# A change to a kernel

A Trainium2 kernel in raw Bass. Each change is traced through the code before it is run; then its result is given, and at the end why.

## The inputs

From the reference program:

~~~python
kernel_name = 'mk_xattn_seq_d4_seqx_r4_6c9fbd'
~~~

The reference program's inputs, by name, type and shape:

~~~text
x: float32 [16, 128, 512]
ctx_2048: float32 [16, 128, 512]
mask_1x1xSxS2_fc1: float32 [1, 1, 128, 128]
mask_Bx1xSxS2_ff1: float32 [16, 1, 128, 128]
mask_Bx1xSxS2_ff0: float32 [16, 1, 128, 128]
mask_BxS2_ik0: int32 [16, 128]
L0_xattn_ln1_s: float32 [512]
L0_xattn_ln1_b: float32 [512]
L0_xattn_w_qkv: float32 [512, 1536]
L0_xattn_b_qkv: float32 [1536]
L0_xattn_w_ao: float32 [512, 512]
L0_xattn_b_ao: float32 [512]
L0_xattn_ln2_s: float32 [512]
L0_xattn_ln2_b: float32 [512]
L0_xattn_w_q: float32 [512, 512]
L0_xattn_b_q: float32 [512]
L0_xattn_w_kv: float32 [512, 1024]
L0_xattn_b_kv: float32 [1024]
L0_xattn_w_co: float32 [512, 512]
L0_xattn_b_co: float32 [512]
L0_xattn_ln3_s: float32 [512]
L0_xattn_ln3_b: float32 [512]
L0_xattn_w1: float32 [512, 2048]
L0_xattn_b1: float32 [2048]
L0_xattn_w2: float32 [2048, 512]
L0_xattn_b2: float32 [512]
L1_xattn_Wq: float32 [512, 512]
L1_xattn_bq: float32 [512]
L1_xattn_Wk: float32 [512, 128]
L1_xattn_bk: float32 [128]
L1_xattn_Wv: float32 [512, 128]
L1_xattn_bv: float32 [128]
L1_xattn_Wo: float32 [512, 512]
L1_xattn_bo: float32 [512]
L1_xattn_gamma: float32 [512]
L1_xattn_beta: float32 [512]
L2_xattn_ln1_w: float32 [512]
L2_xattn_ln1_b: float32 [512]
L2_xattn_ln2_w: float32 [512]
L2_xattn_ln2_b: float32 [512]
L2_xattn_maa_x: float32 [512]
L2_xattn_maa_w1: float32 [512, 160]
L2_xattn_maa_w2: float32 [5, 32, 512]
L2_xattn_maa_stack: float32 [1, 5, 512]
L2_xattn_time_decay: float32 [512]
L2_xattn_td_w1: float32 [512, 64]
L2_xattn_td_w2: float32 [64, 512]
L2_xattn_u: float32 [32, 16, 1]
L2_xattn_Wr: float32 [512, 512]
L2_xattn_Wk: float32 [512, 512]
L2_xattn_Wv: float32 [512, 512]
L2_xattn_Wg: float32 [512, 512]
L2_xattn_Wo: float32 [512, 512]
L2_xattn_gn_w: float32 [512]
L2_xattn_gn_b: float32 [512]
L2_xattn_ffn_maa_k: float32 [512]
L2_xattn_ffn_maa_r: float32 [512]
L2_xattn_Wfk: float32 [512, 512]
L2_xattn_Wfr: float32 [512, 512]
L2_xattn_Wfv: float32 [512, 512]
L3_xattn_q_w: float32 [512, 512]
L3_xattn_q_b: float32 [512]
L3_xattn_kv_w: float32 [512, 1024]
L3_xattn_kv_b: float32 [1024]
L3_xattn_out_w: float32 [512, 512]
L3_xattn_out_b: float32 [512]
L3_xattn_postnorm_w: float32 [512]
L3_xattn_mlp_w1: float32 [512, 2048]
L3_xattn_mlp_b1: float32 [2048]
L3_xattn_mlp_w2: float32 [2048, 512]
L3_xattn_mlp_b2: float32 [512]
~~~

## The kernel

This version passes the check below. Parts that the changes do not touch are left out, as marked.

~~~python
from contextlib import ExitStack
import numpy as np
import concourse.bass as bass
from concourse import mybir
F32 = mybir.dt.float32
I32 = mybir.dt.int32
ALU = mybir.AluOpType
ACT = mybir.ActivationFunctionType
AX = mybir.AxisListType
B = 16
T = 128
D = 512
C = D // 128
SL = 2
NIT = B // SL
TT = SL * T
# ... lines 17 to 20 left out
NMIX = 5
DD = 64
# ... lines 23 to 35 stand in the diff
        engine.wait_ge(sem, count)
class Ring:
    def __init__(self, name, sem, banks, items):
        assert len(items) % len(banks) == 0
        self.banks, self.items = banks, {item: n for n, item in enumerate(items)}
# ... lines 41 to 45 left out
    def bank(self, item):
        return self.banks[self.index(item)]
    def full_sem(self, item):
        return self.full[self.index(item)]
    def free_sem(self, item):
        return self.free[self.index(item)]
# ... lines 52 to 57 left out
    def uses_with(self, it, item):
        return it * self.per_bank + self.items[item] // len(self.banks) + 1
    def wait_free(self, engine, it, start=None, read=()):
        need = {}
        for item in read:
# ... lines 63 to 65 left out
        for bank, uses in need.items():
# ... lines 67 to 75 left out
        if item in self.ahead:
# ... lines 77 to 82 left out
    def uses_with(self, it, item):
        return self.uses_before(it, item) + 1
# ... lines 85 to 106 left out
def bcast(ap, shape, axis):
    return ap.unsqueeze(axis).to_broadcast(shape)
def sequences(engine, it):
    return [it * SL + k if isinstance(it, int) else engine.snap(it * SL + k) for k in range(SL)]
def row_stats(nc, dve, rows, stats, touched, sems, it, eps, mean_square=False):
# ... lines 112 to 119 left out
    if mean_square:
        nc.vector.tensor_tensor(stats[:, :, 8:9], stats[:, :, 6:7], stats[:, :, 6:7], ALU.mult).then_inc(var_done, 1)
        dve.wait_ge(var_done, it * 2 + 1)
        nc.vector.scalar_tensor_tensor(stats[:, :, 9:10], stats[:, :, 8:9], eps, stats[:, :, 7:8],
                                       ALU.add, ALU.add).then_inc(var_done, 1)
    else:
        nc.vector.tensor_scalar(stats[:, :, 9:10], stats[:, :, 7:8], eps, None, ALU.add).then_inc(var_done, 2)
def rstd_on_pool(nc, pool, stats, rstd, minus_half, var_done, rstd_done, it):
# ... lines 128 to 134 stand in the diff
    NK = 2 * T if latent else T
    KB = NK // 128
    NH = 32 if grouped else 16
    HD = D // NH
    U = 2 * SL if grouped or latent else SL
    UPS = U // SL
    HU = NH // UPS
    DVE_COPIES, ACT_COPIES = (0, 1), (2, 3)
    PARTS = 2
    HP = HU // PARTS
    scale = cfg["scale"]
    Wq, Wk, Wv, Wo = weights
    ident, minus_half = const["ident"], const["minus_half"]
# ... lines 148 to 164 stand in the diff
        def ps(name, shape):
            return stack.enter_context(nc.psum_tensor(f"{kind}_{name}", shape, F32))
        sem = Semaphores(nc, kind, stack)
        x = sb("x", [128, SL, D])
        xres = sb("xres", [128, SL, D])
        xn = sb("xn", [128, SL, D]) if normed else None
# ... lines 171 to 183 stand in the diff
        S = sb("scores", [128, 2, 16, 128])
        negmax = sb("negmax", [128, 2, HU])
        rowsum = sb("rowsum", [128, SL, NH])
# ... lines 187 to 218 stand in the diff
        block = stack.enter_context(nc.Block())
        @block.sync
        def _(sp):
            def load(it, after=None):
# ... lines 223 to 232 left out
                for k in range(SL):
# ... lines 234 to 249 left out
                    else:
                        sp.dma_start(msk[:, k, :], mask[seq[k]]).then_inc(mask_loaded[k], 16)
            def store(it):
                seq = sequences(sp, it)
                for k in range(SL):
                    if grouped:
                        sp.wait_ge(y_done, it * SL + k + 1)
                    else:
# ... lines 258 to 263 stand in the diff
                load(it + 1, after=it)
                store(it)
            store(NIT - 1)
            sp.wait_ge(stored, 16 * B)
        @block.gpsimd
        def _(pool):
            def norm_scale(it):
                rstd_on_pool(nc, pool, stats, rstd, minus_half, norm_sems[2], rstd_done, it)
# ... lines 272 to 280 stand in the diff
                if kind == "self" and isinstance(it, int) and it == 0:
                    const["rows_load"].wait(pool)
                for k in range(SL):
# ... lines 284 to 286 left out
                    elif not isinstance(it, int) or it > 0:
                        pool.wait_ge(pj.free_sem(("out", k)), pj.uses_with(it - 1, ("out", k)))
                    nc.gpsimd.tensor_tensor(xres[:, k, :], x[:, k, :], row(cfg["bo"]), ALU.add)\
                        .then_inc(xres_done, 1)
                if normed:
                    add_bias(it, 0, 0)
                    if not last:
                        norm_scale(it + 1)
                    for part in range(1, PARTS):
# ... lines 296 to 301 stand in the diff
            if grouped:
                norm_scale(NIT - 1)
        @block.scalar
        def _(act):
# ... lines 306 to 310 left out
            def rows_features(it):
                for k in range(SL):
                    act.wait_ge(pj.full_sem(("x", k)), pj.uses_with(it, ("x", k)))
                    nc.scalar.copy(src_t[:, :, k, NK - T:NK],
                                   pj.bank(("x", k))[:, :].rearrange("p (c t) -> p c t", c=C))\
# ... lines 316 to 350 stand in the diff
                    nc.scalar.copy(PT[:, r, :, :], pt.bank((u, r))[:, :].rearrange("p (i t) -> p i t", i=4))\
                        .then_inc(pt.free_sem((u, r)), 1)
            def body(it, last=False):
                for u in range(U - 1):
# ... lines 355 to 362 stand in the diff
                    queries_keys(it + 1, "q")
                if last:
                    copy_probs(it, U - 2)
                exponentials(it, U - 1)
                if not last:
                    queries_keys(it + 1, "k" if normed else "qk")
# ... lines 369 to 377 stand in the diff
            run_iterations(act, body)
        @block.vector
        def _(dve):
# ... lines 381 to 386 stand in the diff
                row_stats(nc, dve, [x[:, k, :] for k in range(SL)], stats, touched, norm_sems, it, cfg["eps"])
            def norm_apply(it):
                dve.wait_ge(rstd_done, it + 1)
                if not isinstance(it, int) or it > 0:
                    dve.wait_ge(pj.full_sem(("x", 1)), pj.uses_with(it - 1, ("x", 1)))
                for k in range(SL):
                    nc.vector.tensor_scalar(xn[:, k, :], x[:, k, :], stats[:, k, 6:7], rstd[:, k, :],
                                            ALU.subtract, ALU.mult).then_inc(xn_done, 1)
            def rows_features(it):
                for k in range(SL):
                    dve.wait_ge(pj.full_sem(("x", k)), pj.uses_with(it, ("x", k)))
                    for c in range(C):
                        last = nc.vector.tensor_scalar(src_t[:, c, k, :], pj.bank(("x", k))[:, c * 128:c * 128 + 128],
# ... lines 400 to 411 stand in the diff
                row_stats(nc, dve, [xres[:, k, :] for k in range(SL)], stats, touched, norm_sems, it, cfg["eps"])
            def output_norm(it):
                dve.wait_ge(rstd_done, it + 1)
                for k in range(SL):
                    nc.vector.tensor_scalar(xres[:, k, :], xres[:, k, :], stats[:, k, 6:7], rstd[:, k, :],
                                            ALU.subtract, ALU.mult).then_inc(y_steps, 1)
                    dve.wait_ge(y_steps, it * 4 + 2 * k + 1)
                    nc.vector.tensor_tensor(xres[:, k, :], xres[:, k, :], row("g_gamma"), ALU.mult)\
# ... lines 420 to 423 left out
            def body(it, last=False):
                if not grouped:
                    for k in range(SL):
                        dve.wait_ge(mask_loaded[k], it * 16 + 16)
                        if latent:
                            wait_count(dve, scores_read, it * U)
                            nc.vector.tensor_scalar(bias[:, k, 0:T], key_mask[:, k, :], 0.0, -3.0e38,
                                                    ALU.is_equal, ALU.mult).then_inc(bias_done, 1)
                        else:
                            wait_count(dve, bias_added, it * U * PARTS)
                            nc.vector.tensor_scalar(bias[:, k, :], msk[:, k, :], 1.0, 10000.0,
                                                    ALU.subtract, ALU.mult).then_inc(bias_done, 1)
                def values(n):
# ... lines 437 to 446 stand in the diff
                    out, src = S[:, u % 2, :, :], sc[:, :, :].rearrange("p r (i t) -> p (r i) t", i=4)
                    if latent:
                        dve.wait_ge(bias_done, it * 2 + k + 1)
                        out = out.rearrange("p (a kb) t -> p a (kb t)", kb=2)
                        src = sc[:, :, :].rearrange("p r (i t) -> p (r i) t", i=2)
                        nc.vector.scalar_tensor_tensor(out, src, scale, bcast(bias[:, k, :], [128, 8, NK], 1),
                                                       ALU.mult, ALU.add).then_inc(scores_read, 1)
# ... lines 454 to 458 left out
                def row_max(u, parts=range(PARTS)):
                    for part in parts:
                        if normed:
# ... lines 462 to 486 stand in the diff
                        copy_probs(u - 1)
                    scale_and_mask(u)
# ... lines 489 to 502 left out
                    else:
# ... lines 504 to 512 left out
                        if grouped and u == 1 and not first_of_all:
# ... lines 514 to 527 stand in the diff
                    else:
                        nc.vector.tensor_tensor(o[:, k, :], pj.bank(("out", k))[:, :], xres[:, k, :], ALU.add)\
# ... lines 530 to 541 left out
        def _(pe):
# ... lines 543 to 584 left out
            def body(it, last=False):
                def begin(item):
                    wait_count(pe, pj.free_sem(item), pj.uses_before(it, item))
                def project_values():
                    kv = ctx_sb if kind in ("cross", "group") else src_t
                    for n in range(v_items):
                        begin(("v", n))
                        k, kb = n // KB, n % KB
                        for c in range(C):
                            product = nc.tensor.matmul(pj.bank(("v", n))[:, 0:vw], kv[:, c, k, kb * 128:kb * 128 + 128],
                                                    Wv[:, c, :], start=c == 0, stop=c == C - 1)
                        product.then_inc(pj.full_sem(("v", n)), 1)
                def scores(u):
# ... lines 598 to 611 stand in the diff
                                m = i + (4 // KB) * (u % UPS)
                                product = nc.tensor.matmul(sc[:, r, i * NK:(i + 1) * NK],
                                                        q_t[32 * r:32 * r + 32, m, k * T:k * T + T],
                                                        k_t[32 * r:32 * r + 32, m, k * NK:(k + 1) * NK],
                                                        start=True, stop=True)
# ... lines 617 to 626 stand in the diff
                    pe.wait_ge(pt.free_sem((u, r)), pt.uses_with(it, (u, r)))
                    if r == 0:
                        if u % UPS == 0:
                            begin(("pv", k))
                        if u == 0:
# ... lines 632 to 650 stand in the diff
                    own_weights.wait(pe, 3)
                project_values()
                for u in range(U):
# ... lines 654 to 657 left out
                        transpose_probs(u, 1)
# ... lines 659 to 665 stand in the diff
                        project(it + 1)
# ... lines 667 to 683 stand in the diff
                    product.then_inc(pj.full_sem(("out", k)), 1)
# ... lines 685 to 687 left out
def mlp_phase(nc, cfg, const, x_in, x_out, x_res, weights, own_weights, next_weights):
    name, rms = cfg["name"], cfg["rms"]
    W1, W2 = weights
    ident, minus_half, vec, row = const["ident"], const["minus_half"], const["vec"], const["row"]
    with ExitStack() as stack:
        def sb(n, shape):
            return stack.enter_context(nc.sbuf_tensor(f"{name}_{n}", shape, F32))
        sem = Semaphores(nc, name, stack)
# ... lines 696 to 712 left out
        stored = sem("stored")
# ... lines 714 to 781 left out
            def normalise(it):
                for k in range(SL):
                    dve.wait_ge(x_loaded[k], it * 16 + 16)
                row_stats(nc, dve, [x[:, k, :] for k in range(SL)], stats, touched, norm_sems, it, cfg["eps"],
                          mean_square=rms)
                dve.wait_ge(rstd_done, it + 1)
                for k in range(SL):
                    if not isinstance(it, int) or it > 0:
                        dve.wait_ge(px.full_sem(("x", k)), px.uses_with(it - 1, ("x", k)))
                    if rms:
                        nc.vector.tensor_scalar(xn[:, k, :], x[:, k, :], rstd[:, k, :], None, ALU.mult)\
                            .then_inc(xn_done, 1)
                    else:
                        nc.vector.tensor_scalar(xn[:, k, :], x[:, k, :], stats[:, k, 6:7], rstd[:, k, :],
                                                ALU.subtract, ALU.mult).then_inc(xn_done, 1)
# ... lines 797 to 844 left out
def recurrence_phase(nc, const, x_in, x_out, ctx, state_t, weights, own_weights, next_weights):
    W, maa_w1, maa_w2a, maa_w2b, td_w1, td_w2 = weights
    ident, minus_half, vec, row = const["ident"], const["minus_half"], const["vec"], const["row"]
    MIX_AT = {1: 0, 0: 1, 2: 2, 3: 3, 4: 4}
    JH = HS // 2
    UNITS = [(m, jh) for m in range(C) for jh in range(2)]
    NU = len(UNITS)
    with ExitStack() as stack:
        def sb(n, shape, dt=F32):
            return stack.enter_context(nc.sbuf_tensor(f"rec_{n}", shape, dt))
        def ps(n, shape):
            return stack.enter_context(nc.psum_tensor(f"rec_{n}", shape, F32))
        sem = Semaphores(nc, "rec", stack)
# ... lines 858 to 875 left out
        k_t = sb("k_t", [128, SL, C, T])
# ... lines 877 to 882 left out
        A = sb("A", [128, JH, T])
        S = [sb(f"S{i}", [128, JH, T]) for i in range(2)]
# ... lines 885 to 915 left out
        stored = sem("stored")
# ... lines 917 to 1369 left out
            def begin(ring, s, item, read=()):
                ring.wait_free(pe, s.it, (item, s.k), [(other, s.k) for other in read])
            def done(ring, s, item, last):
                last.then_inc(ring.full_sem((item, s.k)), 1)
            def transpose(ring, s, item, src):
                for c in range(C):
                    last = nc.tensor.transpose(ring.bank((item, s.k))[:, c * 128:c * 128 + 128], src(c), ident)
                done(ring, s, item, last)
# ... lines 1378 to 1552 left out
    def __init__(self, sem, name, pairs, late=()):
        self.loads = [(sem(f"weights_{name}{n}"), dst, src, n in late) for n, (dst, src) in enumerate(pairs)]
    def start(self, engine, late=False):
        for loaded, dst, src, is_late in self.loads:
            if is_late == late:
                engine.dma_start(dst, src).then_inc(loaded, 16)
    def wait(self, engine, which=None):
        for loaded, *_ in self.loads if which is None else [self.loads[which]]:
            engine.wait_ge(loaded, 16)
def build(nc, a, out):
    with ExitStack() as stack:
        def sb(name, shape, dt=F32):
            return stack.enter_context(nc.sbuf_tensor(name, shape, dt))
        def sem(name):
            return stack.enter_context(nc.semaphore(name))
        rows_between = [nc.dram_tensor(f"rows_{n}", (B, T, D), F32, kind="Internal").ap() for n in "ABCDEF"]
        offsets, width = {}, 0
# ... lines 1570 to 1572 left out
        vectors = sb("vectors", [128, width])
        rows = sb("rows", [128, len(ROWS), D])
# ... lines 1575 to 1583 stand in the diff
        }
        def view(region, parts):
            at, out = 0, []
# ... lines 1587 to 1596 left out
        A_w = view(region_a, square)
        A_load = WeightLoad(sem, "A", list(zip(A_w, [a[f"A_w{i}"] for i in "qkvo"])), late=range(4))
        C_w, C_load = load("C", region_a, mlp, [a["C_w1"], a["C_w2"]])
# ... lines 1600 to 1602 left out
        E_load = WeightLoad(sem, "E", list(zip(E_w[:10], E_sources)) + [
# ... lines 1604 to 1609 left out
        memset_done = sem("memset_done")
# ... lines 1611 to 1639 stand in the diff
            recurrence_phase(nc, const, rD, rE, a["s0"], a["state_t"],
                             (W, E_w[8], maa_w2a, maa_w2b, E_w[9], td_w2), E_load, F_load)
# ... lines 1642 to 1648 stand in the diff
def layout(i):
    g = {k: np.asarray(v) for k, v in i.items()}
    def w(m):
        return m.reshape(-1, 128, m.shape[1]).transpose(1, 0, 2)
    def cols(v):
        return v.reshape(-1, 128).T
    L0, L1, L2, L3 = (f"L{n}_xattn_" for n in range(4))
    qkv, kv = g[L0 + "w_qkv"], g[L0 + "w_kv"]
    bqkv, bkv = g[L0 + "b_qkv"], g[L0 + "b_kv"]
    pkv, pbkv = g[L3 + "kv_w"], g[L3 + "kv_b"]
# ... lines 1659 to 1679 stand in the diff
        "x": g["x"], "ctx_t": ctx.reshape(B, T, C, 128).transpose(0, 3, 2, 1),
        "state_t": ctx[:, 0:2, :].reshape(B, 2, C, 128).transpose(0, 3, 1, 2),
# ... lines 1682 to 1684 left out
        "vectors": np.concatenate([cols(vec[n]) for n, _ in VECTORS], axis=1),
        "rows": np.concatenate([row[n] for n in ROWS]).reshape(1, -1),
# ... lines 1687 to 1692 stand in the diff
        "D_wq": w(gq), "D_wk": w(g[L1 + "Wk"]), "D_wv": w(g[L1 + "Wv"]), "D_wo": w(g[L1 + "Wo"]),
        "maa_w1": w(g[L2 + "maa_w1"]), "maa_w2": g[L2 + "maa_w2"].reshape(NMIX * DM, D),
        "td_w1": w(g[L2 + "td_w1"]), "td_w2": g[L2 + "td_w2"],
# ... lines 1696 to 1701 stand in the diff
    return {k: np.ascontiguousarray(v) for k, v in a.items()}
# ... lines 1703 to 1713 left out
~~~

## The check

Each version is built for the chip and then run in the instruction-level simulator with its race detector on. The run must end, and the outputs must be finite and agree with the reference within bounds. A version can fail by a data race, a semaphore race, a deadlock, NaN or inf, wrong values, a read of memory that it has not written, or a refusal by the build. The simulator fills memory that was never written with NaN and refuses most reads of bytes that still belong to an earlier tile.

## Change 1, to the kernel above

~~~diff
--- before.py
+++ after.py
@@ -23,13 +23,13 @@
 HS = 16
 NHR = D // HS
 HPT = 128 // HS
-VECTORS = [("ln1_s", 4), ("ln1_b", 4), ("b_q0", 4), ("b_k0", 4), ("b_v0", 4),
-           ("ln2_s", 4), ("ln2_b", 4), ("b_q1", 4), ("b_k1", 4), ("b_v1", 4),
+VECTORS = [("ln1_s", 4), ("ln1_b", 4), ("b_q0", 4), ("b_k0", 4),
+           ("ln2_s", 4), ("ln2_b", 4), ("b_q1", 4), ("b_k1", 4),
            ("ln3_s", 4), ("ln3_b", 4), ("b1", 16),
-           ("g_bq", 4), ("g_bk", 1), ("g_bv", 4),
+           ("g_bq", 4), ("g_bk", 1),
            ("r_ln1_w", 4), ("r_ln1_b", 4), ("r_ln2_w", 4), ("r_ln2_b", 4), ("maa_x", 4),
            ("maa_stack", 20), ("time_decay", 4), ("u", 4), ("ffn_k", 4), ("ffn_r", 4),
-           ("p_bq", 4), ("p_bk", 4), ("p_bv", 4), ("p_norm", 4), ("p_b1", 16)]
+           ("p_bq", 4), ("p_bk", 4), ("p_norm", 4), ("p_b1", 16)]
 ROWS = ["b_ao", "b_co", "b2", "g_bo", "g_gamma", "g_beta", "gn_w", "gn_b", "p_bo", "p_b2"]
 def wait_count(engine, sem, count):
     if not isinstance(count, int) or count > 0:
@@ -128,7 +128,7 @@
     pool.wait_ge(var_done, it * 2 + 2)
     nc.gpsimd.tensor_tensor(rstd[:, :, 0:1], stats[:, :, 9:10], minus_half[:, 0:SL].unsqueeze(2), ALU.pow)\
         .then_inc(rstd_done, 1)
-def attention_phase(nc, cfg, const, x_in, x_out, ctx_t, mask, weights, own_weights, next_weights):
+def attention_phase(nc, cfg, const, x_in, x_out, ctx_t, mask, value_bias, weights, own_weights, next_weights):
     kind = cfg["kind"]
     normed = kind in ("self", "cross")
     grouped, latent = kind == "group", kind == "latent"
@@ -148,17 +148,15 @@
     vec, row = const["vec"], const["row"]
     def early_transposes(u):
         return latent or grouped and u > 0
-    def blocks(u):
-        out = []
-        for r in range(4):
-            for i in range(4):
-                if grouped:
-                    out.append(((4 * (r % 2) + i) * 4 + 2 * (u % 2) + r // 2, 0))
-                elif latent:
-                    out.append((4 * (2 * (u % 2) + i // 2) + r, i % 2))
-                else:
-                    out.append((4 * i + r, 0))
-        return out
+    def slots(b):
+        return [4 * r + b for r in range(4)]
+    def head_slots(j):
+        first = 4 * (j % 4) + KB * (j // 4)
+        return slice(first, first + KB)
+    def sum_column(u, j):
+        if grouped:
+            return (2 * (u % 2) + j // 8) * 8 + 2 * (j % 4) + j // 4 % 2
+        return 8 * (u % UPS) + j if latent else j
     with ExitStack() as stack:
         def sb(name, shape, dt=F32):
             return stack.enter_context(nc.sbuf_tensor(f"{kind}_{name}", shape, dt))
@@ -171,13 +169,14 @@
         stats = sb("stats", [128, SL, 10])
         rstd = sb("rstd", [128, SL, 1])
         touched = sb("touched", [128, 1])
+        v_bias = sb("v_bias", [128, D])
         src_t = sb("src_t", [128, C, SL, NK])
         ctx_sb = sb("ctx_t", [128, C, SL, T]) if kind in ("cross", "group") else None
         q_t = sb("q_t", [128, C, TT])
-        k_t = sb("k_t", [128, 1 if grouped else C, SL * NK])
-        k_diag = sb("k_diag", [128, SL, 8, T]) if grouped else None
+        k_t = sb("k_t", [128, C, SL * NK]) if not grouped else None
+        k_pair = sb("k_pair", [128, SL, 2, T]) if grouped else None
         vw = 128 if grouped else D
-        v = sb("v", [128, SL, KB, vw])
+        v = sb("v", [128, SL, KB, 256 if grouped else D])
         msk = sb("mask", [128, SL, NK]) if not latent else None
         bias = sb("bias", [128, SL, NK]) if not grouped else None
         key_mask = sb("key_mask", [128, SL, T], I32) if latent else None
@@ -187,32 +186,37 @@
         rinv = sb("rinv", [128, SL, NH])
         PT = sb("probs_t", [128, 4, 4, 128])
         o = sb("o", [128, SL, D])
+        ri = sb("ri", [128, D])
+        rinv_by_feature = sb("rinv_by_feature", [128, SL, D])
         o_t = sb("o_t", [128, SL, C, T])
         sc = ps("sc", [128, 4, BANK])
         pj_banks = [ps(f"pj{i}", [128, BANK]) for i in range(2)]
         pt_banks = [ps(f"pt{i}", [128, BANK]) for i in range(2)]
         k_items = v_items = 4 if latent else 2
-        early_ot = [("pv", 0), ("ot", 0)] if U == 4 else []
+        early_ot = [("pv", 0), ("ri", 0)] if U == 4 else []
         pj = AheadRing("pj", sem, pj_banks, before=[("v", n) for n in range(v_items)] + early_ot,
                        ahead=[("x", 0), ("x", 1), ("q", 0), ("q", 1)] + [("k", n) for n in range(k_items)],
-                       after=[(w, k) for w in ("pv", "ot", "out") for k in range(SL) if (w, k) not in early_ot])
+                       after=[item for item in [("pv", 0), ("ri", 0), ("pv", 1), ("ri", 1), ("out", 0), ("out", 1)]
+                              if item not in early_ot])
         pt = Ring("pt", sem, pt_banks, [(u, r) for u in range(U) for r in range(4)])
         x_loaded = [sem(f"x_loaded{k}") for k in range(SL)]
         ctx_loaded = [sem(f"ctx_loaded{k}") for k in range(SL)]
         mask_loaded = [sem(f"mask_loaded{k}") for k in range(SL)]
         stored = sem("stored")
+        v_bias_loaded = sem("v_bias_loaded")
         norm_sems = (sem("stat_done"), sem("aggr_done"), sem("var_done"))
         rstd_done = sem("rstd_done")
         xn_done = sem("xn_done")
         xres_done = sem("xres_done")
         bias_done = sem("bias_done")
-        diag_done = sem("diag_done")
+        padded = sem("padded")
         scores_ready = sem("scores_ready")
         scores_read = sem("scores_read")
         bias_added = sem("bias_added")
         max_done = sem("max_done")
         exp_done = sem("exp_done")
         rinv_done = sem("rinv_done")
+        rinv_spread = sem("rinv_spread")
         y_steps = sem("y_steps")
         y_done = sem("y_done")
         stack.callback(sem.clear)
@@ -258,6 +262,7 @@
                         sp.wait_ge(pj.free_sem(("out", k)), pj.uses_with(it, ("out", k)))
                     sp.dma_start(x_out[seq[k]], o[:, k, :]).then_inc(stored, 16)
             load(0)
+            sp.dma_start(v_bias[:, :], value_bias.to_broadcast([128, D])).then_inc(v_bias_loaded, 16)
             load(1, after=0)
             store(0)
             with sp.Fori(1, NIT - 1) as it:
@@ -272,9 +277,15 @@
             def add_bias(it, u, part):
                 pool.wait_ge(bias_done, it * 2 + u + 1)
                 pool.wait_ge(scores_read, it * U + u + 1)
-                at = slice(part * HP, (part + 1) * HP)
-                nc.gpsimd.tensor_tensor(S[:, u, at, :], S[:, u, at, :], bcast(bias[:, u, :], [128, HP, T], 1),
+                half = S[:, u, :, :].rearrange("p (r h) t -> p r h t", r=4)[:, :, 2 * part:2 * part + 2, :]
+                nc.gpsimd.tensor_tensor(half, half,
+                                        bias[:, u, :].unsqueeze(1).unsqueeze(1).to_broadcast([128, 4, 2, T]),
                                         ALU.add).then_inc(bias_added, 1)
+            def spread_inverse(it, k):
+                pool.wait_ge(rinv_done, it * 2 + k + 1)
+                by_head = bcast(rinv[:, k, :], [128, NH, HD], 2)
+                nc.gpsimd.tensor_tensor(rinv_by_feature[:, k, :].rearrange("p (h d) -> p h d", h=NH),
+                                        by_head, bcast(const["ones"][:, 0:NH], [128, NH, HD], 2), ALU.mult).then_inc(rinv_spread, 1)
             def body(it, last=False):
                 if grouped and not (isinstance(it, int) and it == 0):
                     norm_scale(it - 1)
@@ -296,6 +307,8 @@
                         add_bias(it, 0, part)
                     for part in range(PARTS):
                         add_bias(it, 1, part)
+                for k in range(SL):
+                    spread_inverse(it, k)
             if normed:
                 norm_scale(0)
             run_iterations(pool, body)
@@ -316,35 +329,27 @@
                         .then_inc(pj.free_sem(("x", k)), 1)
             def queries_keys(it, part=("q", "k")):
                 for w, n_items, bias_name in (("q", 2, cfg["bq"]), ("k", k_items, cfg["bk"])):
-                    for n in range(n_items if w in part else 0):
+                    for n in range(n_items if w in part and not (w == "k" and grouped) else 0):
                         act.wait_ge(pj.full_sem((w, n)), pj.uses_with(it, (w, n)))
                         bank = pj.bank((w, n))
-                        if w == "k" and grouped:
-                            last = nc.scalar.activation(k_t[:, 0, n * T:(n + 1) * T], bank[:, 0:T],
-                                                        ACT.Identity, bias=vec(bias_name, 0))
-                        else:
-                            per = 1 if w == "k" and latent else 2
-                            width = TT if w == "q" else SL * NK
-                            dst = q_t if w == "q" else k_t
-                            for i in range(per):
-                                last = nc.scalar.activation(dst[:, n * per + i, :], bank[:, i * width:(i + 1) * width],
-                                                            ACT.Identity, bias=vec(bias_name, n * per + i))
+                        per = 1 if w == "k" and latent else 2
+                        width = TT if w == "q" else SL * NK
+                        dst = q_t if w == "q" else k_t
+                        for i in range(per):
+                            last = nc.scalar.activation(dst[:, n * per + i, :], bank[:, i * width:(i + 1) * width],
+                                                        ACT.Identity, bias=vec(bias_name, n * per + i))
                         last.then_inc(pj.free_sem((w, n)), 1)
             def exponentials(it, u):
                 if u % UPS == 0:
                     wait_count(act, rinv_done, it * 2)
-                for j, h in enumerate([h for h, kb in blocks(u) if kb == 0]):
+                for j in range(HU):
                     if j % HP == 0:
                         act.wait_ge(max_done, (it * U + u) * PARTS + j // HP + 1)
-                    nc.scalar.activation(S[:, u % 2, j * KB:(j + 1) * KB, :], S[:, u % 2, j * KB:(j + 1) * KB, :],
-                                         ACT.Exp, bias=negmax[:, u % 2, j:j + 1],
-                                         accum_out=rowsum[:, u // UPS, h:h + 1]).then_inc(exp_done, 1)
-            def output_features(it, k):
-                act.wait_ge(pj.full_sem(("ot", k)), pj.uses_with(it, ("ot", k)))
-                for c in range(C):
-                    last = nc.scalar.activation(o_t[:, k, c, :], pj.bank(("ot", k))[:, c * 128:c * 128 + 128],
-                                                ACT.Identity, bias=vec(cfg["bv"], c))
-                last.then_inc(pj.free_sem(("ot", k)), 1)
+                    at = head_slots(j)
+                    nc.scalar.activation(S[:, u % 2, at, :], S[:, u % 2, at, :],
+                                         ACT.Exp, bias=negmax[:, u % 2, at.start // KB:at.start // KB + 1],
+                                         accum_out=rowsum[:, u // UPS, sum_column(u, j):sum_column(u, j) + 1])\
+                        .then_inc(exp_done, 1)
             def copy_probs(it, u):
                 for r in ACT_COPIES:
                     act.wait_ge(pt.full_sem((u, r)), pt.uses_with(it, (u, r)))
@@ -355,8 +360,6 @@
                     if not normed and u > 0:
                         copy_probs(it, u - 1)
                     exponentials(it, u)
-                if early_ot:
-                    output_features(it, 0)
                 if not normed and not last:
                     rows_features(it + 1)
                 if normed and not last:
@@ -369,9 +372,6 @@
                 if not last:
                     copy_probs(it, U - 2)
                 copy_probs(it, U - 1)
-                if not early_ot:
-                    output_features(it, 0)
-                output_features(it, 1)
             if not normed:
                 rows_features(0)
             queries_keys(0)
@@ -381,6 +381,10 @@
             if latent:
                 nc.vector.memset(bias[:, :, T:NK], 0.0).then_inc(y_steps, 1)
                 dve.wait_ge(y_steps, 1)
+            if grouped:
+                nc.vector.memset(v[:, :, :, :], 0.0).then_inc(padded, 1)
+                dve.wait_ge(padded, 1)
+            dve.wait_ge(v_bias_loaded, 16)
             def norm_stats(it):
                 for k in range(SL):
                     dve.wait_ge(x_loaded[k], it * 16 + 16)
@@ -400,12 +404,14 @@
                                                        vec(cfg["ln_s"], c), vec(cfg["ln_b"], c), ALU.mult, ALU.add)
                     last.then_inc(pj.free_sem(("x", k)), 1)
             def key_blocks(it):
-                for k in range(SL):
-                    dve.wait_ge(pj.free_sem(("k", k)), pj.uses_with(it, ("k", k)))
-                    wait_count(dve, scores_ready, it * U)
-                    nc.vector.tensor_tensor(k_diag[:, k, :, :], bcast(k_t[:, 0, k * T:k * T + T], [128, 8, T], 1),
-                                            bcast(const["head_mask"], [128, 8, T], 2), ALU.mult)\
-                        .then_inc(diag_done, 1)
+                wait_count(dve, scores_ready, it * U)
+                for k in range(SL):
+                    dve.wait_ge(pj.full_sem(("k", k)), pj.uses_with(it, ("k", k)))
+                    for i in range(2):
+                        last = nc.vector.tensor_scalar(k_pair[:, k, i, :], pj.bank(("k", k))[:, 0:T],
+                                                       vec(cfg["bk"], 0), const["parity"][:, i:i + 1],
+                                                       ALU.add, ALU.mult)
+                    last.then_inc(pj.free_sem(("k", k)), 1)
             def output_stats(it):
                 for k in range(SL):
                     dve.wait_ge(pj.free_sem(("out", k)), pj.uses_with(it, ("out", k)))
@@ -437,10 +443,16 @@
                     dve.wait_ge(pj.full_sem(("v", n)), pj.uses_with(it, ("v", n)))
                     bank = pj.bank(("v", n))
                     if grouped:
-                        dst, src = v[:, n, 0, :], bank[:, 0:128]
+                        for i in range(2):
+                            pairs = "p (a i d) -> p a i d"
+                            last = nc.vector.tensor_tensor(
+                                v[:, n, 0, :].rearrange(pairs, i=2, d=32)[:, :, i, 16 * i:16 * i + 16],
+                                bank[:, 0:128].rearrange(pairs, i=2, d=16)[:, :, i, :],
+                                v_bias[:, 0:128].rearrange(pairs, i=2, d=16)[:, :, i, :], ALU.add)
+                        last.then_inc(pj.free_sem(("v", n)), 1)
                     else:
-                        dst, src = v[:, n // KB, n % KB, :], bank[:, :]
-                    nc.vector.tensor_copy(dst, src).then_inc(pj.free_sem(("v", n)), 1)
+                        nc.vector.tensor_tensor(v[:, n // KB, n % KB, :], bank[:, :], v_bias[:, :], ALU.add)\
+                            .then_inc(pj.free_sem(("v", n)), 1)
                 def scale_and_mask(u):
                     k = u // UPS
                     dve.wait_ge(scores_ready, it * U + u + 1)
@@ -462,25 +474,26 @@
                             dve.wait_ge(bias_added, (it * U + u) * PARTS + part + 1)
                         else:
                             dve.wait_ge(scores_read, it * U + u + 1)
-                        nc.vector.tensor_reduce(out=negmax[:, u % 2, part * HP:(part + 1) * HP],
-                                                in_=S[:, u % 2, part * HP * KB:(part + 1) * HP * KB, :]
-                                                .rearrange("p (h b) t -> p h (b t)", b=KB),
+                        heads = slice(part * HP // 4, (part + 1) * HP // 4)
+                        nc.vector.tensor_reduce(out=negmax[:, u % 2, :].rearrange("p (r h) -> p r h", r=4)[:, :, heads],
+                                                in_=S[:, u % 2, :, :].rearrange("p (r h b) t -> p r h (b t)", r=4, b=KB)
+                                                [:, :, heads, :],
                                                 op=ALU.max, axis=AX.X, negate=True).then_inc(max_done, 1)
                 def copy_probs(u):
                     for r in DVE_COPIES:
                         dve.wait_ge(pt.full_sem((u, r)), pt.uses_with(it, (u, r)))
                         nc.vector.tensor_copy(PT[:, r, :, :], pt.bank((u, r))[:, :].rearrange("p (i t) -> p i t", i=4))\
                             .then_inc(pt.free_sem((u, r)), 1)
-                def normalise(k):
+                def invert_sums(k):
                     dve.wait_ge(exp_done, it * U * HU + (k + 1) * UPS * HU)
                     nc.vector.reciprocal(rinv[:, k, :], rowsum[:, k, :]).then_inc(rinv_done, 1)
-                    dve.wait_ge(rinv_done, it * 2 + k + 1)
+                def normalise(k):
+                    dve.wait_ge(pj.full_sem(("ri", k)), pj.uses_with(it, ("ri", k)))
+                    nc.vector.tensor_copy(ri[:, :], pj.bank(("ri", k))[:, :]).then_inc(pj.free_sem(("ri", k)), 1)
+                    dve.wait_ge(pj.free_sem(("ri", k)), pj.uses_with(it, ("ri", k)))
                     dve.wait_ge(pj.full_sem(("pv", k)), pj.uses_with(it, ("pv", k)))
-                    wait_count(dve, stored, it * 32)
-                    nc.vector.tensor_tensor(o[:, k, :].rearrange("p (h d) -> p h d", h=NH),
-                                            pj.bank(("pv", k))[:, :].rearrange("p (h d) -> p h d", h=NH),
-                                            bcast(rinv[:, k, :], [128, NH, HD], 2), ALU.mult)\
-                        .then_inc(pj.free_sem(("pv", k)), 1)
+                    nc.vector.tensor_tensor(o_t[:, k, :, :].rearrange("p c t -> p (c t)"), pj.bank(("pv", k))[:, :],
+                                            ri[:, :], ALU.mult).then_inc(pj.free_sem(("pv", k)), 1)
                 first_of_all = isinstance(it, int) and it == 0
                 for u in range(U):
                     if u > 0 and early_transposes(u - 1):
@@ -514,14 +527,18 @@
                             output_stats(it - 1)
                             output_norm(it - 1)
                         if u % UPS == 0:
+                            invert_sums(u // UPS - 1)
                             normalise(u // UPS - 1)
+                if grouped and not last:
+                    key_blocks(it + 1)
+                invert_sums(SL - 1)
                 copy_probs(U - 1)
                 normalise(SL - 1)
-                if grouped and not last:
-                    key_blocks(it + 1)
                 for k in range(SL):
                     dve.wait_ge(pj.full_sem(("out", k)), pj.uses_with(it, ("out", k)))
                     dve.wait_ge(xres_done, it * 2 + k + 1)
+                    if not grouped:
+                        wait_count(dve, stored, it * 32)
                     if grouped:
                         nc.vector.tensor_tensor(xres[:, k, :], pj.bank(("out", k))[:, :], xres[:, k, :], ALU.add)\
                             .then_inc(pj.free_sem(("out", k)), 1)
@@ -598,14 +615,13 @@
                     k = u // UPS
                     for item in pj.latest([("q", 0), ("q", 1)] + [("k", i) for i in range(k_items)]):
                         pe.wait_ge(pj.free_sem(item), pj.uses_with(it, item))
-                    if grouped:
-                        pe.wait_ge(diag_done, it * 2 + k + 1)
                     wait_count(pe, scores_read, it * U + u)
                     if grouped:
-                        for r in range(4):
-                            j, half = 2 * (u % 2) + r // 2, r % 2
-                            product = nc.tensor.matmul(sc[:, r, :], q_t[:, j, k * T:k * T + T],
-                                                    k_diag[:, k, 4 * half:4 * half + 4, :], start=True, stop=True)
+                        for i in range(2):
+                            for r in range(4):
+                                product = nc.tensor.matmul(sc[:, r, i * 256:(i + 1) * 256],
+                                                           q_t[32 * r:32 * r + 32, 2 * (u % 2) + i, k * T:k * T + T],
+                                                           k_pair[32 * r:32 * r + 32, k, :, :], start=True, stop=True)
                     else:
                         for i in range(4 // KB):
                             for r in range(4):
@@ -617,10 +633,10 @@
                     product.then_inc(scores_ready, 1)
                 def transpose_probs(u, r):
                     wait_count(pe, pt.free_sem((u, r)), pt.uses_before(it, (u, r)))
-                    pe.wait_ge(exp_done, it * U * HU + u * HU + (r + 1) * HU // 4)
-                    for i in range(4):
+                    pe.wait_ge(exp_done, it * U * HU + u * HU + (4 * (r // 2 + 1) if latent else 4 * (r + 1)))
+                    for i, slot in enumerate(slots(r)):
                         product = nc.tensor.transpose(pt.bank((u, r))[:, i * 128:i * 128 + 128],
-                                                   S[:, u % 2, 4 * r + i, :], ident)
+                                                   S[:, u % 2, slot, :], ident)
                     product.then_inc(pt.full_sem((u, r)), 1)
                 def weigh_values(u, r):
                     k = u // UPS
@@ -632,19 +648,23 @@
                             for item in pj.latest([("v", n) for n in range(v_items)]):
                                 if pj.index(item) != pj.index(("pv", 0)):
                                     pe.wait_ge(pj.free_sem(item), pj.uses_with(it, item))
-                    for i, (h, kb) in enumerate(blocks(u)[4 * r:4 * r + 4]):
-                        f = (h // 4) * HD if grouped else h * HD
-                        product = nc.tensor.matmul(pj.bank(("pv", k))[:, h * HD:(h + 1) * HD], PT[:, r, i, :],
-                                                v[:, k, kb, f:f + HD], start=kb == 0, stop=kb == KB - 1)
+                    first = not (grouped or latent) or r % 2 == 0
+                    final = not (grouped or latent) or r % 2 == 1
+                    chunk = r if normed else 2 * (u % 2) + r // 2
+                    for i in range(4):
+                        f = (2 * i + r % 2) * 32 if grouped else (4 * chunk + i) * 32
+                        product = nc.tensor.matmul(
+                            pj.bank(("pv", k))[32 * i:32 * i + 32, chunk * 128:chunk * 128 + 128],
+                            v[:, k, r % 2 if latent else 0, f:f + 32], PT[:, r, i, :], start=first, stop=final)
                     if u % UPS == UPS - 1 and r == 3:
                         product.then_inc(pj.full_sem(("pv", k)), 1)
-                def transpose_output(k):
-                    begin(("ot", k))
-                    pe.wait_ge(pj.free_sem(("pv", k)), pj.uses_with(it, ("pv", k)))
+                def spread_sums(k):
+                    begin(("ri", k))
+                    pe.wait_ge(rinv_spread, it * 2 + k + 1)
                     for c in range(C):
-                        product = nc.tensor.transpose(pj.bank(("ot", k))[:, c * 128:c * 128 + 128],
-                                                   o[:, k, c * 128:c * 128 + 128], ident)
-                    product.then_inc(pj.full_sem(("ot", k)), 1)
+                        product = nc.tensor.transpose(pj.bank(("ri", k))[:, c * 128:c * 128 + 128],
+                                                      rinv_by_feature[:, k, c * 128:c * 128 + 128], ident)
+                    product.then_inc(pj.full_sem(("ri", k)), 1)
                 scores(0)
                 if isinstance(it, int) and it == 0:
                     own_weights.wait(pe, 2)
@@ -659,7 +679,7 @@
                     if u + 1 < U:
                         scores(u + 1)
                     if u + 2 == U and early_ot:
-                        transpose_output(0)
+                        spread_sums(0)
                         if not last:
                             transpose_rows(it + 1)
                     if u + 2 == U and not last:
@@ -667,17 +687,17 @@
                     if not early_transposes(u):
                         transpose_probs(u, 0)
                         transpose_probs(u, 1)
+                    if normed and u == 1:
+                        spread_sums(0)
                     for r in (2, 3):
                         weigh_values(u, r - 2)
                         transpose_probs(u, r)
                     weigh_values(u, 2)
                     weigh_values(u, 3)
-                if not early_ot:
-                    transpose_output(0)
-                transpose_output(1)
+                spread_sums(1)
                 for k in range(SL):
                     begin(("out", k))
-                    pe.wait_ge(pj.free_sem(("ot", k)), pj.uses_with(it, ("ot", k)))
+                    pe.wait_ge(pj.free_sem(("pv", k)), pj.uses_with(it, ("pv", k)))
                     for c in range(C):
                         product = nc.tensor.matmul(pj.bank(("out", k))[:, :], o_t[:, k, c, :], Wo[:, c, :],
                                                 start=c == 0, stop=c == C - 1)
@@ -1575,9 +1595,11 @@
         ident = sb("ident", [128, 128])
         head_mask = sb("head_mask", [128, HPT])
         minus_half = sb("minus_half", [128, NHR])
+        parity = sb("parity", [128, 2])
+        ones = sb("ones", [128, NHR])
         region_a = sb("region_a", [128, 8 * C * D + C * (NMIX * DM + DD) + 3 * D])
         const = {
-            "ident": ident[:, :], "minus_half": minus_half, "head_mask": head_mask[:, :],
+            "ident": ident[:, :], "minus_half": minus_half, "head_mask": head_mask[:, :], "parity": parity, "ones": ones,
             "vec": lambda name, c: vectors[:, offsets[name] + c:offsets[name] + c + 1],
             "row": lambda name: rows[:, ROWS.index(name), :],
             "sel_dram": a["sel"],
@@ -1611,29 +1633,31 @@
         with nc.Block() as block:
             @block.sync
             def _(sp):
-                pairs = [(vectors[:, :], a["vectors"]), (ident[:, :], a["ident"]), (head_mask[:, :], a["head_mask"])]
+                pairs = [(vectors[:, :], a["vectors"]), (ident[:, :], a["ident"]), (head_mask[:, :], a["head_mask"]),
+                         (parity[:, :], a["parity"])]
                 for dst, src in pairs:
                     sp.dma_start(dst, src).then_inc(setup, 16)
                 sp.wait_ge(setup, 16 * len(pairs))
             @block.gpsimd
             def _(pool):
                 nc.gpsimd.memset(minus_half[:, :], -0.5).then_inc(memset_done, 1)
+                nc.gpsimd.memset(ones[:, :], 1.0).then_inc(memset_done, 1)
         SELF = dict(kind="self", scale=32 ** -0.5, eps=1e-5, ln_s="ln1_s", ln_b="ln1_b", bq="b_q0", bk="b_k0",
-                    bv="b_v0", bo="b_ao")
+                    bo="b_ao")
         CROSS = dict(kind="cross", scale=32 ** -0.5, eps=1e-5, ln_s="ln2_s", ln_b="ln2_b", bq="b_q1", bk="b_k1",
-                     bv="b_v1", bo="b_co")
-        GROUP = dict(kind="group", scale=16 ** -0.5, eps=1e-6, bq="g_bq", bk="g_bk", bv="g_bv", bo="g_bo")
-        LATENT = dict(kind="latent", scale=1.0 / 32, bq="p_bq", bk="p_bk", bv="p_bv", bo="p_bo")
+                     bo="b_co")
+        GROUP = dict(kind="group", scale=16 ** -0.5, eps=1e-6, bq="g_bq", bk="g_bk", bo="g_bo")
+        LATENT = dict(kind="latent", scale=1.0 / 32, bq="p_bq", bk="p_bk", bo="p_bo")
         ctx_t = a["ctx_t"]
         rA, rB, rC, rD, rE, rF = rows_between
         with nc.sbuf_tensor("region_b", [128, 4 * C * D], F32) as region_b:
             B_w, B_load = load("B", region_b, square, [a[f"B_w{i}"] for i in "qkvo"])
             D_w, D_load = load("D", region_b, [(C, D), (C, 128), (C, 128), (C, D)], [a[f"D_w{i}"] for i in "qkvo"])
-            attention_phase(nc, SELF, const, a["x"], rA, ctx_t, a["mask_self"], A_w, A_load, B_load)
-            attention_phase(nc, CROSS, const, rA, rB, ctx_t, a["mask_cross"], B_w, B_load, C_load)
+            attention_phase(nc, SELF, const, a["x"], rA, ctx_t, a["mask_self"], a["bv_self"], A_w, A_load, B_load)
+            attention_phase(nc, CROSS, const, rA, rB, ctx_t, a["mask_cross"], a["bv_cross"], B_w, B_load, C_load)
             mlp_phase(nc, dict(name="mlp", rms=False, eps=1e-5, ln_s="ln3_s", ln_b="ln3_b", b1="b1", b2="b2"),
                       const, rB, rC, None, C_w, C_load, D_load)
-            attention_phase(nc, GROUP, const, rC, rD, ctx_t, a["mask_group"], D_w, D_load, E_load)
+            attention_phase(nc, GROUP, const, rC, rD, ctx_t, a["mask_group"], a["bv_group"], D_w, D_load, E_load)
         with nc.sbuf_tensor("F_query_key", [128, 2 * C * D], F32) as F_query_key:
             F_w, F_load = load("F", F_query_key, square[:2], [a["F_wq"], a["F_wk"]])
             W = dict(zip(rec_names, E_w))
@@ -1642,7 +1666,7 @@
             with nc.sbuf_tensor("F_value_out", [128, 2 * C * D], F32) as F_value_out:
                 late_w = view(F_value_out, square[2:])
                 F_load.loads += WeightLoad(sem, "F_late", list(zip(late_w, [a["F_wv"], a["F_wo"]])), late=(0, 1)).loads
-                attention_phase(nc, LATENT, const, rE, rF, ctx_t, a["key_mask"], F_w + late_w, F_load,
+                attention_phase(nc, LATENT, const, rE, rF, ctx_t, a["key_mask"], a["bv_latent"], F_w + late_w, F_load,
                                 G_load)
         mlp_phase(nc, dict(name="pmlp", rms=True, eps=1e-6, ln_s="p_norm", b1="p_b1", b2="p_b2"),
                   const, rF, out, rE, G_w, G_load, None)
@@ -1659,21 +1683,22 @@
     ctx = g["ctx_2048"]
     gq = g[L1 + "Wq"].reshape(D, 8, 4, 16).transpose(0, 2, 1, 3).reshape(D, D)
     gbq = g[L1 + "bq"].reshape(8, 4, 16).transpose(1, 0, 2).reshape(D)
-    gbv = np.broadcast_to(g[L1 + "bv"].reshape(8, 1, 16), (8, 4, 16)).reshape(D)
+    gbv = np.pad(g[L1 + "bv"], (0, D - 128))
     vec = {
-        "ln1_s": g[L0 + "ln1_s"], "ln1_b": g[L0 + "ln1_b"], "b_q0": bqkv[:D], "b_k0": bqkv[D:2 * D], "b_v0": bqkv[2 * D:],
-        "ln2_s": g[L0 + "ln2_s"], "ln2_b": g[L0 + "ln2_b"], "b_q1": g[L0 + "b_q"], "b_k1": bkv[:D], "b_v1": bkv[D:],
+        "ln1_s": g[L0 + "ln1_s"], "ln1_b": g[L0 + "ln1_b"], "b_q0": bqkv[:D], "b_k0": bqkv[D:2 * D],
+        "ln2_s": g[L0 + "ln2_s"], "ln2_b": g[L0 + "ln2_b"], "b_q1": g[L0 + "b_q"], "b_k1": bkv[:D],
         "ln3_s": g[L0 + "ln3_s"], "ln3_b": g[L0 + "ln3_b"], "b1": g[L0 + "b1"],
-        "g_bq": gbq, "g_bk": g[L1 + "bk"], "g_bv": gbv,
+        "g_bq": gbq, "g_bk": g[L1 + "bk"],
         "r_ln1_w": g[L2 + "ln1_w"], "r_ln1_b": g[L2 + "ln1_b"], "r_ln2_w": g[L2 + "ln2_w"], "r_ln2_b": g[L2 + "ln2_b"],
         "maa_x": g[L2 + "maa_x"], "maa_stack": g[L2 + "maa_stack"].reshape(-1), "time_decay": g[L2 + "time_decay"],
         "u": g[L2 + "u"].reshape(-1), "ffn_k": g[L2 + "ffn_maa_k"], "ffn_r": g[L2 + "ffn_maa_r"],
-        "p_bq": g[L3 + "q_b"], "p_bk": pbkv[0::2], "p_bv": pbkv[1::2], "p_norm": g[L3 + "postnorm_w"],
+        "p_bq": g[L3 + "q_b"], "p_bk": pbkv[0::2], "p_norm": g[L3 + "postnorm_w"],
         "p_b1": g[L3 + "mlp_b1"],
     }
     row = {"b_ao": g[L0 + "b_ao"], "b_co": g[L0 + "b_co"], "b2": g[L0 + "b2"], "g_bo": g[L1 + "bo"],
            "g_gamma": g[L1 + "gamma"], "g_beta": g[L1 + "beta"], "gn_w": g[L2 + "gn_w"], "gn_b": g[L2 + "gn_b"],
            "p_bo": g[L3 + "out_b"], "p_b2": g[L3 + "mlp_b2"]}
+    bv = {"self": bqkv[2 * D:], "cross": bkv[D:], "group": gbv, "latent": pbkv[1::2]}
     p = np.arange(128)
     sel = (p[:, None, None] == (p[None, None, :] // HS) * HS + np.arange(HS)[None, :, None]).astype(np.float32)
     a = {
@@ -1687,6 +1712,7 @@
         "ident": np.eye(128, dtype=np.float32),
         "head_mask": (p[:, None] // HS == np.arange(HPT)[None, :]).astype(np.float32),
         "sel": sel.reshape(128, HS * 128),
+        "parity": (p[:, None] // HS % 2 == np.arange(2)[None, :]).astype(np.float32),
         "A_wq": w(qkv[:, :D]), "A_wk": w(qkv[:, D:2 * D]), "A_wv": w(qkv[:, 2 * D:]), "A_wo": w(g[L0 + "w_ao"]),
         "B_wq": w(g[L0 + "w_q"]), "B_wk": w(kv[:, :D]), "B_wv": w(kv[:, D:]), "B_wo": w(g[L0 + "w_co"]),
         "C_w1": w(g[L0 + "w1"]), "C_w2": w(g[L0 + "w2"]),
@@ -1696,6 +1722,8 @@
         "F_wq": w(g[L3 + "q_w"]), "F_wk": w(pkv[:, 0::2]), "F_wv": w(pkv[:, 1::2]), "F_wo": w(g[L3 + "out_w"]),
         "G_w1": w(g[L3 + "mlp_w1"]), "G_w2": w(g[L3 + "mlp_w2"]),
     }
+    for kind, bias in bv.items():
+        a["bv_" + kind] = bias.reshape(1, D)
     for name, key in (("k", "Wk"), ("v", "Wv"), ("r", "Wr"), ("g", "Wg"), ("o", "Wo"),
                       ("fk", "Wfk"), ("fr", "Wfr"), ("fv", "Wfv")):
         a["E_w" + name] = w(g[L2 + key].T)
~~~

### Trace

1. Hunks in order.
- `VECTORS` loses the four value-bias entries. `attention_phase` gains `value_bias`.
- `blocks` becomes `slots`, `head_slots` and `sum_column`.
- SBUF: adds `v_bias`, `k_pair`, `ri`, `rinv_by_feature`. `k_diag` goes, and grouped `v` is 256 wide.
- `pj` items: `ot` becomes `ri`, in the order pv0, ri0, pv1, ri1, out0, out1. Semaphores added: `v_bias_loaded`, `padded`, `rinv_spread`. `diag_done` goes.
- SP loads `v_bias`. Pool gets a strided `add_bias` and `spread_inverse`.
- ACT drops the grouped k copy and `output_features`, and reorders the exponentials.
- DVE: `key_blocks` reads PSUM, `values` adds the bias, the row maximum is strided, `normalise` is split and `key_blocks` moves.
- PE: paired grouped scores, new transposes, transposed PV in 32-row pieces, `spread_sums`.
- Setup adds `parity` and `ones`. `layout` changes the biases and adds `parity` and `bv_*`.

2. Softmax slots, ungrouped. Scores put head 4m+r in slot 4r+i. `head_slots(j)` gives slot 4*(j%4)+j//4, so for self and cross j is head j and `sum_column` = j. The first maximum part covers h=0,1, which are j=0..7 and match `j // HP`. In latent, j=5 gives slots 6:8 and `negmax` column 3, which is r=1, h=1 in the 4x2 layout. The columns agree.

3. Does a transpose read a slot before its exponential? For KB=1, r=2 reads slots 2,6,10,14, written by j=8..11, and the wait is 12. In latent, r=0,1 wait for 4 and r=2,3 for 8. Each wait covers its slots.

4. PV accumulation. Output partitions 32*i with a 32-column stationary operand form a legal column tile. In grouped and latent, r=0 starts chunk c in quadrant i and r=1 adds to the same columns. The start of r=2 clears only the bits of the bank and quadrant, as the Trainium skill's PSUM page states, and chunk c is already complete. The data stays.

5. `rinv` and `rinv_by_feature` reuse. DVE writes `rinv` for the next trip only after `normalise` waited for `ri` full. That follows PE's `rinv_spread` wait, and hence Pool's read. Pool rewrites `rinv_by_feature` after `rinv_done`, incremented by DVE after PE's transposes of the old contents. That chain orders both reuses. `ones` and `parity` are written in the setup block. NHR = 32 covers NH = 32.

6. Can the new waits form a cycle? In self and cross at u=1, `spread_sums(0)` needs bank 1 freed by k1 of it+1, which ACT does after the exponentials of u=1. The old `pv0` needed k0 freed at that same ACT point. Pool reaches the spread after its u=1 bias adds.
In grouped, `begin(("pv", 1))` at u=2 waits for k0 of it+1, now freed by DVE in `key_blocks(it + 1)`. Before that DVE needs probabilities 2 with r=0,1, which the early transposes supply ahead of `weigh_values(2, 0)`, and scores(3), which PE issued earlier. `key_blocks` then comes before `copy_probs(3)`, so PE is released. The printed order holds no cycle; some DVE lines of the u loop are left out.

7. `k_pair`: rewritten after `scores_ready` reaches it*U, and the PE reads sit behind the k `free_sem`. `o_t`: rewritten after the previous trip's `out` full. `ri`: the DVE copy is followed by a wait on its own increment. `o`: `wait_count(dve, stored, it * 32)` moved to its new writer. `v`: the memset is followed by `dve.wait_ge(padded, 1)`.

8. Space in latent. Phase tensors: x and xres 8192, src_t 8192, q_t 4096, k_t 8192, v 8192, bias and key_mask 3072, S 16384, PT 8192, v_bias 2048, o 4096, ri 2048, rinv_by_feature 4096, o_t 4096, small 412: 81,308 bytes. Outside: rows 20,480, F regions 32,768, vectors and constants about 1,400. `region_a` is 75,264 bytes if DM is 32, a value left out of the print. The total is near 211,200 against about 212,800, so it fits under that assumption.

9. Grouped head order. `gq` transposes (8, 4, 16) to (4, 8, 16), so q chunk m holds group g=m with partition kv*16+d. Slot 4r+2i+par pairs q chunk 2*(u%2)+i with kv head 2r+par. For u=0, r=1, i=1, par=0 that is g=1, kv=2. `sum_column` gives g*8+kv = 10.

10. PV for that slot. It is transposed in PT index r=2 at i=1, so chunk = 2*0+2//2 = 1 and output partitions are 32:64. The value block is f = 2*32 = 64, with kv 2 in its first 16 columns and zeros after. The r=3 piece adds kv 3 in the upper 16. The result is chunk g, partition kv*16+d: feature g*128+kv*16+d. `rinv_by_feature` expands column g*8+kv over 16 features and so agrees with it.

11. Does the output projection use that order? It multiplies `o_t[:, k, c, :]` by `Wo[:, c, :]`. `layout` still has `"D_wo": w(g[L1 + "Wo"])`, the original row order. The removed code settles what that order is: `blocks` gave h = kv*4+g, and it wrote `o` at h*HD, so the row is kv*64+g*16+d. The removed `gbv` was also laid out as (8, 4, 16).

12. By hand: head g=1, kv=2, d=0 now sits at feature 160. `Wo` row 160 belongs to kv=2, g=2. Its proper row is 2*64+16 = 144. Feature 16 (g=0, kv=1) meets the row of kv=0, g=1, whose values differ. Only 2 of 32 heads coincide. Is `Wo` permuted elsewhere? The later printed additions to `a` set only `bv_*` and `E_w*`, and `D_w` loads `a["D_wo"]` directly. Nothing undoes the mismatch.

13. Remaining places. `gbv` padded to 512 is read only in 0:128, in kv,d order, which fits `v`. Pool's `half` AP has three free dims and lies in SBUF. `key_blocks` takes one PSUM input with [P,1] scalars, legal on DVE.

14. Weighing: no ordering fault was found, and space is tight but appears to fit. The grouped output reaches `Wo` in (g, kv, d) order while the weight rows remain (kv, g, d), on every schedule and in every trip. The values stay finite, since the normalised phase outputs carry no new division or unwritten read. The forecast is wrong values from the group attention onward. The remaining doubts are a tolerance wide enough to hide the permutation and the space total.

Verdict before the run: it gives wrong values (chance of passing: 5 in 100).

### Result

The version failed with a data race.

~~~text
RaceCondition: Single-core race (core 0)
WRITE(group_o) without proper synchronization with prior op READ(group_o) that updates group_stored to 208, but this WRITE only waited on group_stored >= 192. The prior op is SDMA packets on HWDGE queue of SP (qSPDynamicHW) engines 0,1,2,3,4,5,6,7,8,9,10,11,12,13,14,15 (#211 on engine 0).
Prior Instruction I-3858 :  SP DMACopy out=[dt.float32@rows_D_set:R[SP_tmp_3856][[512, 128], [1, 512]], R64[SP_bcreg1_lo:SP_bcreg1_hi]] in=[dt.float32@group_o_set:[[1024, 128], [1, 512]], R64[SP_bcreg1_lo:SP_bcreg1_hi]] queue=qSPDynamicHW mode=Copy oob_is_err=True cce_op=AluOpType.bypass single_packet=False ant_dge_precooked=True  update:S[group_stored]+=16
Current Instruction I-4672 : DVE TensorTensor wait:S[group_y_steps]>=30 out=[dt.float32@group_o_set:[[1024, 128], [1, 512]]] in=[dt.float32@group_xres_set:[[1024, 128], [1, 512]], dt.float32@rows_set+2560:[[5120, 128], [1, 512]]] op=AluOpType.add  update:S[group_y_done]++1
~~~

## Trying a fix

The DVE write of `group_o` waits `y_steps` >= 30. In `output_norm(it)` with its `it * 4 + 2 * k` pattern, that fits trip 7, k=0. The earlier reader is trip 6's k=0 store, the 13th, which brings `group_stored` to 208; the write is ordered only behind 192, twelve stores. The removed `normalise` held `wait_count(dve, stored, it * 32)` in every kind. The change puts it under `if not grouped`, but grouped `o` still has a writer, likely in the left-out end of `output_norm`. A repair must demand 7*32 = 224 there. Before the k loop is the right place, since every later store needs this call's `y_done`; the body's wait would be one trip too early. Separately, steps 11 and 12 found the `Wo` row order wrong, so `D_wo` is permuted like `gq`.

~~~diff
--- before.py
+++ after.py
@@ -419,4 +419,5 @@
             def output_norm(it):
                 dve.wait_ge(rstd_done, it + 1)
+                wait_count(dve, stored, it * 32)
                 for k in range(SL):
                     nc.vector.tensor_scalar(xres[:, k, :], xres[:, k, :], stats[:, k, 6:7], rstd[:, k, :],
@@ -1717,5 +1718,6 @@
         "B_wq": w(g[L0 + "w_q"]), "B_wk": w(kv[:, :D]), "B_wv": w(kv[:, D:]), "B_wo": w(g[L0 + "w_co"]),
         "C_w1": w(g[L0 + "w1"]), "C_w2": w(g[L0 + "w2"]),
-        "D_wq": w(gq), "D_wk": w(g[L1 + "Wk"]), "D_wv": w(g[L1 + "Wv"]), "D_wo": w(g[L1 + "Wo"]),
+        "D_wq": w(gq), "D_wk": w(g[L1 + "Wk"]), "D_wv": w(g[L1 + "Wv"]),
+        "D_wo": w(g[L1 + "Wo"].reshape(8, 4, 16, D).transpose(1, 0, 2, 3).reshape(D, D)),
         "maa_w1": w(g[L2 + "maa_w1"]), "maa_w2": g[L2 + "maa_w2"].reshape(NMIX * DM, D),
         "td_w1": w(g[L2 + "td_w1"]), "td_w2": g[L2 + "td_w2"],
~~~

The wait covers both stores of every earlier trip, and SP issues those before it needs this trip's `y_done`, so no cycle appears. Later `stored` increments are ordered after the wait. The weight rows now run (g, kv, d), matching `o_t`, which removes the value fault that the race hid. The build got through, so space fits. What remains is a fault in the latent phase, which the run had not yet reached. Chance of passing: 82 in 100.

The patched version passed the check.

The run confirms both hunks together, on no chip; neither was tested alone, so the `D_wo` hunk rests on steps 11 and 12. The patch cures the race. It holds back all of `output_norm`, although likely only its left-out last add writes `o`. "the body's wait would be one trip too early" is false: `body(7)` would ask `it * 32` = 224 before `output_norm(7)`, so that wait moved out of `if not grouped:` should also do. That variant was not run, and the call of `output_norm(7)` is in left-out lines.

## Why change 1 failed

The rule comes from the message and the code: a DVE write must be ordered after the completion of an earlier SP DMA that reads its bytes, by a wait of its own or by one that comes before it. The Trainium skill's DMA page says that only the full increment means all data landed, and that the engines finish independently. Before the change, DVE passed the wait in grouped `normalise` before it reached `output_norm` of the same trip. Which chain gives the smaller guaranteed count, and why earlier trips were not reported, the print does not show. A chip could store overwritten rows.

The second fault has its rule in the printed layouts: the rows of a weight must stand in the feature order of the operand that they are contracted with. The removed `blocks` wrote `o` in the order of `Wo`.

The trace in hindsight. Step 7 failed: "`o`: `wait_count(dve, stored, it * 32)` moved to its new writer." The new line stands under `if not grouped:`, and the grouped branch writes `xres`. It was assumed that one writer served all kinds. The grouped branch of `store` waits for `y_done` and then reads `o`, so `output_norm` was left uncovered. Step 14's "no ordering fault was found" falls with it.

Steps 11 and 12 found a second fault, which the patched version removes by permuting `D_wo`. Its wrong values were not run, since the race stopped the version first.

To carry over. When a change removes a buffer's early write together with the wait on its store, list the remaining writers for each `kind` and check that the moved wait is reached in each branch, here before the write of `o` in `output_norm`.
